# A change to a kernel

A Trainium2 kernel in raw Bass. Each change is traced through the code before it is run; then its result is given, and at the end why.

## The inputs

From the reference program:

~~~python
kernel_name = 'mk_gnn_preln_d2_gnn_r8_91cdb6'
~~~

The reference program's inputs, by name, type and shape:

~~~text
x: float32 [6250, 128]
src: int32 [206250]
dst: int32 [206250]
edge_attr_50: float32 [206250, 50]
edge_type_3: int32 [206250]
node_type_3: int32 [6250]
L0_gnn_emb_table: float32 [3, 128]
L0_gnn_W: float32 [3, 128, 128]
L0_gnn_att_src: float32 [3, 128]
L0_gnn_att_dst: float32 [3, 128]
L0_gnn_bias: float32 [3, 128]
L1_gnn_fW1: float32 [50, 128]
L1_gnn_fb1: float32 [128]
L1_gnn_fW2: float32 [128, 128]
L1_gnn_fb2: float32 [128]
L1_gnn_dW: float32 [128, 128]
L1_gnn_db: float32 [128]
L1_gnn_uW1: float32 [128, 128]
L1_gnn_ub1: float32 [128]
L1_gnn_uW2: float32 [128, 128]
L1_gnn_ub2: float32 [128]
~~~

## The kernel

This version passes the check below. Parts that the changes do not touch are left out, as marked.

~~~python
import numpy as np
import concourse.bass as bass
from concourse import mybir
from contextlib import ExitStack
N, D, NT, RBF = 6250, 128, 3, 50
E = 206250
P = 128
CH = 6
UE = CH * P
SL = 6
NU = -(-E // (UE * SL)) * SL
TURNS = NU // SL
EP = NU * UE
W = 32
KEYS = NT * W
G = 7
TILES = -(-N // P)
GROUPS = TILES // G
GN = G * P
NP = TILES * P
NW = NP + W
PASSES = NP // W
ROW = 132
TQ = NU // 3
SLOPE = 0.2
EPS = 1e-5
BIG = 1e30
assert TILES % G == 0 and TQ <= P and GN // 2 <= 512
fp32, bf16 = mybir.dt.float32, mybir.dt.bfloat16
i32, u16 = mybir.dt.int32, mybir.dt.uint16
ALU, ACT, AX = mybir.AluOpType, mybir.ActivationFunctionType, mybir.AxisListType
def gather(eng, out, table, idx, done):
    eng.indirect_dma_start(out=out, out_offset=None, in_=table[:, :],
                           in_offset=bass.IndirectOffsetOnAxis(ap=idx, axis=0)).then_inc(done, 16)
# ... lines 35 to 51 stand in the diff
        self.base_i = sb("base_i", [P, NU], i32)
        self.wide = sb("wide", [P, 1])
        self.narrow = sb("narrow", [P, 1])
# ... lines 55 to 72 stand in the diff
        lim = ctx.enter_context(nc.sbuf_tensor("lim", [P, 2, NU], fp32))
        col = ctx.enter_context(nc.sbuf_tensor("col", [P, 2, 3], fp32))
        span = ctx.enter_context(nc.sbuf_tensor("span", [P, NU], fp32))
        top = ctx.enter_context(nc.sbuf_tensor("top", [P, 1], fp32))
        ps_t = [ctx.enter_context(nc.psum_tensor(f"ps_t{k}", [P, 512], fp32)) for k in range(2)]
        ps_b = [ctx.enter_context(nc.psum_tensor(f"ps_b{k}", [P, 512], fp32)) for k in range(2)]
        sem = lambda name: ctx.enter_context(nc.semaphore("pe_" + name))
        cst_in, dst_in, typ_in = sem("cst_in"), sem("dst_in"), sem("typ_in")
        lims, turned, cols, spread, steps = sem("lims"), sem("turned"), sem("cols"), sem("spread"), sem("steps")
        block = ctx.enter_context(nc.Block())
        @block.sync
        def _(sp):
            sp.dma_start(h.cst[:, :], a["cst"][:, :]).then_inc(cst_in, 16)
            sp.dma_start(dst_i[:, :, :], a["dst"][:, :, :]).then_inc(dst_in, 16)
            sp.dma_start(typ_i[:, :, :], a["edge_type_3"][:, :, :]).then_inc(typ_in, 16)
        @block.vector
        def _(dve):
            nc.vector.memset(h.sweep[:, :], 0.0)
            dve.wait_ge(dst_in, 16)
            nc.vector.tensor_reduce(out=lim[:, 0, :], in_=dst_i[:, :, :], op=ALU.min, axis=AX.X)
# ... lines 93 to 99 stand in the diff
                                        op=op, axis=AX.X).then_inc(cols, 1)
            dve.wait_ge(spread, 1)
            nc.vector.tensor_copy(h.ubase[:, :], ps_b[0][:, 0:NU]).then_inc(steps, 1)
            dve.wait_ge(steps, 1)
            nc.vector.tensor_tensor(span[:, :], ps_b[1][:, 0:NU], h.ubase[:, :], ALU.subtract).then_inc(steps, 1)
            dve.wait_ge(steps, 2)
            nc.vector.tensor_reduce(out=top[:, :], in_=span[:, :], op=ALU.max, axis=AX.X).then_inc(steps, 1)
# ... lines 107 to 112 left out
        def _(pe):
            pe.wait_ge(cst_in, 16)
            pe.wait_ge(lims, 1)
            for k in range(2):
                for q in range(3):
                    last = nc.tensor.transpose(ps_t[k][0:TQ, q * P:(q + 1) * P], lim[:, k, q * TQ:(q + 1) * TQ], h.ident)
# ... lines 119 to 126 left out
def prepare_nodes(nc, h, a, acc, state, table):
    with ExitStack() as ctx:
        sb = lambda name, shape, dt=fp32: ctx.enter_context(nc.sbuf_tensor("pn_" + name, shape, dt))
        pb = lambda name: ctx.enter_context(nc.psum_tensor("pn_" + name, [P, 1024], fp32))
        sem = lambda name: ctx.enter_context(nc.semaphore("pn_" + name))
        wt, att, emb = sb("wt", [P, NT, D]), sb("att", [P, 2 * NT]), sb("emb", [3, D])
        score = sb("score", [P, 2 * NT])
# ... lines 134 to 137 left out
        x, xc, sq = sb("x", [P, G, D]), sb("xc", [P, G, D]), sb("sq", [P, G, D])
        mean, var = sb("mean", [P, G]), sb("var", [P, G])
        dev, inv = sb("dev", [P, G]), sb("inv", [P, G])
# ... lines 141 to 143 left out
        ps_s = ctx.enter_context(nc.psum_tensor("ps_s", [P, 512], fp32))
        w_in, att_in, emb_in, x_in, nt_in, out_done = sem("w_in"), sem("att_in"), sem("emb_in"), sem("x_in"), sem("nt_in"), sem("out_done")
        sc_ps, sc_ok, x_used, nt_used, onehot, emb_ok = sem("sc_ps"), sem("sc_ok"), sem("x_used"), sem("nt_used"), sem("onehot"), sem("emb_ok")
        n_sum, n_mean, n_cen, n_sq, n_var, n_dev, n_inv = (sem(f"n_{k}") for k in ("sum", "mean", "cen", "sq", "var", "dev", "inv"))
        n_nrm, feat, xt_ps, xt_ok, as_ps, as_ok = sem("n_nrm"), sem("feat"), sem("xt_ps"), sem("xt_ok"), sem("as_ps"), sem("as_ok")
        row_ps, row_out, m_ok, acc_ok, cleared, prep = sem("row_ps"), sem("row_out"), sem("m_ok"), sem("acc_ok"), sem("cleared"), sem("prep")
        eps = sb("eps", [P, 1])
        epsilon, rows_free = sem("epsilon"), sem("rows_free")
        block = ctx.enter_context(nc.Block())
# ... lines 153 to 220 left out
        def _(act):
            act.wait_ge(epsilon, 1)
            act.sem_inc(row_out, 1)
            with act.Fori(0, GROUPS) as g:
                act.wait_ge(n_var, g + 1)
                nc.scalar.activation(dev[:, :], var[:, :], ACT.Sqrt, bias=eps[:, :], scale=1.0 / D).then_inc(n_dev, 1)
                for t in range(NT):
                    act.wait_ge(row_ps, g * NT + t + 1)
                    nc.scalar.copy(state[0:64, t, bass.ds(g * GN, GN)].rearrange("p (k n) -> p k n", k=2),
                                   ps_r[0:64, :].rearrange("p (k n) -> p k n", k=2)[:, :, 0:GN // 2]).then_inc(row_out, 1)
        @block.vector
        def _(dve):
# ... lines 233 to 242 left out
            with dve.Fori(0, GROUPS) as g:
# ... lines 244 to 265 left out
                dve.wait_ge(xt_ps, g + 1)
                dve.wait_ge(acc_ok, g + 1)
                nc.vector.tensor_copy(xt[:, :], ps_x[:, 0:GN]).then_inc(xt_ok, 1)
                dve.wait_ge(as_ps, g + 1)
                nc.vector.tensor_copy(rows[:, :, D:D + NT], ps_s[:, 8:8 + NT * G].rearrange("p (t k) -> p t k", k=NT)).then_inc(as_ok, 1)
                dve.wait_ge(row_out, NT * g + NT + 1)
                nc.vector.scalar_tensor_tensor(out=state[32:64, :, bass.ds(g * GN, GN)], in0=state[32:64, :, bass.ds(g * GN, GN)],
# ... lines 273 to 279 stand in the diff
        ins.then_inc(steps, 1)
        dve.wait_ge(steps, r * STEPS + done[0])
    link(nc.vector.tensor_tensor(h.base[:, :], h.ubase[:, :], h.narrow[:, :].to_broadcast([P, NU]), ALU.mult))
    link(nc.vector.tensor_tensor(h.base[:, :], h.base[:, :], h.sweep[:, :].to_broadcast([P, NU]), ALU.add))
    nc.vector.tensor_copy(h.base_i[:, :], h.base[:, :])
    link(nc.vector.tensor_tensor(rel, h.dst[:, :, :], h.base[:, :].unsqueeze(2).to_broadcast([P, NU, CH]), ALU.subtract))
# ... lines 286 to 295 stand in the diff
    nc.vector.tensor_scalar(h.key[:, :, :], rel, -1.0, None, ALU.add).then_inc(key_ready, 1)
    dve.wait_ge(key_ready, r + 1)
    dve.sem_inc(begun, 1)
def pass_count(eng, h):
    return eng.value_load(h.passes[0:1, 0:1], min_val=1, max_val=PASSES)
def bases(nc, engine, h, first, count):
    return nc.values_load_multi_w_load_instructions(h.base_i[0:1, bass.ds(first, count)], engines=[engine],
# ... lines 303 to 307 left out
def load_indices(sp, a, h, idx, idx_in, gathered, landed, also=lambda r, i, s: None):
# ... lines 309 to 323 left out
    sp.sem_inc(landed, 1)
def gather_units(pool, h, table, xg, width, idx, idx_in, gathered, xg_free, pool_turn):
    with pool.Fori(0, pass_count(pool, h)) as r:
        with pool.Fori(0, TURNS) as i:
            for s in range(SL):
                pool.wait_ge(idx_in[s], 16 * (r * TURNS + i + 1))
                pool.wait_ge(xg_free, (r * TURNS + i) * SL + s + 1)
# ... lines 331 to 340 stand in the diff
        sem = lambda name: ctx.enter_context(nc.semaphore("ae_" + name))
# ... lines 342 to 426 stand in the diff
                    win = bass.ds(base, W)
                    dve.wait_ge(s_sum, n)
                    if not fresh:
                        dve.wait_ge(s_acc, n - 1)
                        dve.wait_ge(s_den, n - 1)
                    nc.vector.tensor_tensor(acc[:, :, win], acc[:, :, win], kv(rescale[:, b, :]), ALU.mult).then_inc(s_scaled, 1)
                    nc.vector.tensor_tensor(state[64:65, :, win], state[64:65, :, win], kv(rescale[64:65, b, :]), ALU.mult).then_inc(s_dscaled, 1)
                def merge_add(n, s, base):
                    b = s % 2
                    win = bass.ds(base, W)
                    dve.wait_ge(s_scaled, n)
# ... lines 438 to 452 stand in the diff
                    for s in range(SL):
                        n, b = (r * TURNS + i) * SL + s + 1, s % 2
                        lag1, lag2 = not (first and s < 1), not (first and s < 2)
                        unit = i * SL + s
# ... lines 457 to 568 stand in the diff
                last.then_inc(s_turned, 1)
                pe.wait_ge(s_ht, g + 1)
                for j in range(G):
# ... lines 572 to 577 stand in the diff
            with act.Fori(0, GROUPS) as g:
                act.wait_ge(s_var, g + 1)
                nc.scalar.activation(dev[:, :], var[:, :], ACT.Sqrt, bias=eps[:, :], scale=1.0 / D).then_inc(s_dev, 1)
                act.wait_ge(s_turned, g + 1)
                nc.scalar.copy(ht[:, :], ps_h[:, 0:GN]).then_inc(s_ht, 1)
                act.wait_ge(s_hd, g + 1)
                act.wait_ge(t_free, g + 1)
# ... lines 585 to 613 stand in the diff
                nc.vector.tensor_tensor(xc[:, :, :], xc[:, :, :], inv[:, :].unsqueeze(2).to_broadcast([P, G, D]), ALU.mult).then_inc(s_nrm, 1)
# ... lines 615 to 621 stand in the diff
        pb = lambda name, n=1024: ctx.enter_context(nc.psum_tensor("ce_" + name, [P, n], fp32))
        sem = lambda name: ctx.enter_context(nc.semaphore("ce_" + name))
        H = UE // 2
        fw1, fb1, fw2, fb2 = sb("fw1", [RBF, D]), sb("fb1", [D, 1]), sb("fw2", [D, D]), sb("fb2", [P, D])
        idx = [sb(f"idx{s}", [P, CH], i32) for s in range(SL)]
        xg = sb("xg", [P, XS, CH, D])
        ea = sb("ea", [RBF, XS, UE])
# ... lines 629 to 631 left out
        rel = sb("rel", [P, NU, CH])
        ps_h = pb("ps_h")
        ps_f = [pb(f"ps_f{b}") for b in range(2)]
        ps_a = [pb(f"ps_a{b}", 512) for b in range(2)]
        idx_in = [sem(f"idx_in{s}") for s in range(SL)]
        sem_landed = sem("landed")
        gathered = [sem(f"gathered{s}") for s in range(XS)]
        ea_in = [sem(f"ea_in{s}") for s in range(XS)]
        (w_in, xg_free, pool_turn, ea_free, steps, key_ready, begun, cleared, s_hid, s_act, s_flt, s_bias, s_hot, s_msg, s_sum, s_acc) = (
            sem("c_" + k) for k in "w_in xg_free pool_turn ea_free steps key_ready begun cleared hid act flt bias hot msg sum acc".split())
        block = ctx.enter_context(nc.Block())
        @block.sync
        def _(sp):
            sp.dma_start(fw1[:, :], a["L1_gnn_fW1"][:, :]).then_inc(w_in, 16)
            sp.dma_start(fb1[:, :], a["L1_gnn_fb1"].rearrange("(f o) -> f o", o=1)).then_inc(w_in, 16)
            sp.dma_start(fw2[:, :], a["L1_gnn_fW2"][:, :]).then_inc(w_in, 16)
            sp.dma_start(fb2[:, :], a["L1_gnn_fb2"].rearrange("(o f) -> o f", o=1).to_broadcast([P, D])).then_inc(w_in, 16)
            def attributes(r, i, s):
                n = (r * TURNS + i) * SL + s + 1
                sp.wait_ge(s_hid, n)
                sp.dma_start(ea[:, s % XS, :], a["edge_attr_50"][:, bass.ds((i * SL + s) * UE, UE)]).then_inc(ea_in[s % XS], 16)
            load_indices(sp, a, h, idx, idx_in, gathered, sem_landed, attributes)
        @block.scalar
        def _(act):
            act.wait_ge(w_in, 64)
            with act.Fori(0, pass_count(act, h)) as r:
                def turn(i, first):
                    for s in range(SL):
                        n, b = (r * TURNS + i) * SL + s + 1, s % 2
                        act.wait_ge(s_hid, n + XS)
                        if not (first and s < 2):
                            act.wait_ge(s_flt, n - 2)
                        nc.scalar.activation(hid[:, b, :].rearrange("p (k e) -> p k e", k=2), ps_h[:, :].rearrange("p (k e) -> p k e", k=2)[:, :, 0:H],
                                             ACT.Silu, bias=fb1[:, :]).then_inc(s_act, 1)
                turns(act, turn)
        @block.gpsimd
        def _(pool):
            gather_units(pool, h, table, xg, D, idx, idx_in, gathered, s_msg, pool_turn)
# ... lines 670 to 680 left out
                def sums(n, s):
                    b = s % 2
                    pe.wait_ge(s_msg, n + XS)
                    for c in range(CH):
                        last = nc.tensor.matmul(ps_a[b][:, 0:W], msg[:, b, c, :], hot[:, b, c, :], start=(c == 0), stop=(c == CH - 1))
                    last.then_inc(s_sum, 1)
# ... lines 687 to 705 left out
        def _(dve):
# ... lines 707 to 711 left out
            with dve.Fori(0, pass_count(dve, h)) as r:
# ... lines 713 to 717 left out
                def messages(n, s, count):
                    b = s % 2
                    dve.wait_ge(s_flt, n)
                    nc.vector.tensor_tensor(flt[:, :, :], ps_f[b][:, 0:CH * D].rearrange("p (c f) -> p c f", c=CH),
                                            fb2[:, :].unsqueeze(1).to_broadcast([P, CH, D]), ALU.add).then_inc(s_bias, 1)
                    dve.wait_ge(s_bias, n)
                    dve.wait_ge(gathered[s % XS], GI * count)
                    nc.vector.tensor_tensor(msg[:, b, :, :], flt[:, :, :], xg[:, s % XS, :, :], ALU.mult).then_inc(s_msg, 1)
# ... lines 726 to 731 left out
                def turn(i, first):
                    back = 0 if first else 2
                    base = bases(nc, mybir.EngineType.DVE, h, i * SL - back, SL + back)
                    for s in range(SL):
                        t = r * TURNS + i
                        n, v = t * SL + s + 1, (s - 1) % SL
                        if not (first and s < 1):
                            one_hot(i * SL + s - 1, v)
                        if not (first and s < 2):
# ... lines 741 to 747 stand in the diff
                one_hot(NU - 1, SL - 1)
                merge(n - 1, SL - 2, base[0], False)
                messages(n, SL - 1, PER * TURNS * (r + 1))
                merge(n, SL - 1, base[1], False)
                dve.wait_ge(s_acc, n)
def finish(nc, h, a, acc, ypre, out):
    with ExitStack() as ctx:
        sb = lambda name, shape, dt=fp32: ctx.enter_context(nc.sbuf_tensor("fi_" + name, shape, dt))
        pb = lambda name: ctx.enter_context(nc.psum_tensor("fi_" + name, [P, 1024], fp32))
        sem = lambda name: ctx.enter_context(nc.semaphore("fi_" + name))
# ... lines 758 to 760 left out
        (w_in, y_in, y_free, out_done, s_u, s_hid, s_v, s_y) = (sem("u_" + k) for k in "w_in y_in y_free out_done u hid v y".split())
        block = ctx.enter_context(nc.Block())
        @block.sync
        def _(sp):
# ... lines 765 to 777 left out
        def _(pe):
            pe.wait_ge(w_in, 64)
            with pe.Fori(0, GROUPS) as g:
                for k in range(2):
                    last = nc.tensor.matmul(ps_u[:, k * 512:k * 512 + GN // 2], w1[:, :], acc[:, bass.ds(g * GN + k * (GN // 2), GN // 2)], start=True, stop=True)
                last.then_inc(s_u, 1)
                pe.wait_ge(s_hid, g + 1)
                for j in range(G):
                    nc.tensor.matmul(ps_y[:, j * P:(j + 1) * P], hid[:, j * P:(j + 1) * P], w2[:, :], start=True, stop=False)
                    last = nc.tensor.matmul(ps_y[:, j * P:(j + 1) * P], h.ones[0:1, :], b2[:, :], start=False, stop=True)
                last.then_inc(s_v, 1)
                pe.wait_ge(s_y, g + 1)
        @block.scalar
        def _(act):
            act.wait_ge(w_in, 64)
            with act.Fori(0, GROUPS) as g:
                act.wait_ge(s_u, g + 1)
                nc.scalar.activation(hid[:, :].rearrange("p (k n) -> p k n", k=2), ps_u[:, :].rearrange("p (k n) -> p k n", k=2)[:, :, 0:GN // 2],
                                     ACT.Silu, bias=b1[:, :]).then_inc(s_hid, 1)
        @block.vector
        def _(dve):
            with dve.Fori(0, GROUPS) as g:
                dve.wait_ge(y_in, 16 * g + 16)
                dve.wait_ge(s_v, g + 1)
                yf = y[:, :, :].rearrange("p t f -> p (t f)")
                nc.vector.tensor_tensor(yf, yf, ps_y[:, 0:GN], ALU.add).then_inc(s_y, 1)
# ... lines 804 to 819 stand in the diff
def kernel(**inputs):
    import concourse.bacc as bacc
    from concourse.bass_utils import run_bass_kernel_spmd
    def padded(v, n, fill):
        return np.concatenate([v, np.full((n - v.shape[0],) + v.shape[1:], fill, v.dtype)])
    def by_unit(v, fill):
# ... lines 826 to 846 left out
~~~

## The check

Each version is built for the chip and then run in the instruction-level simulator with its race detector on. The run must end, and the outputs must be finite and agree with the reference within bounds. A version can fail by a data race, a semaphore race, a deadlock, NaN or inf, wrong values, a read of memory that it has not written, or a refusal by the build. The simulator fills memory that was never written with NaN and refuses most reads of bytes that still belong to an earlier tile.

## Change 1, to the kernel above

~~~diff
--- before.py
+++ after.py
@@ -35,17 +35,14 @@
 class Held:
     def __init__(self, nc, ctx):
         sb = lambda name, shape, dt=fp32: ctx.enter_context(nc.sbuf_tensor(name, shape, dt))
-        self.cst = sb("cst", [P, 7 * P + KEYS])
+        self.cst = sb("cst", [P, 4 * P + KEYS])
         c = self.cst
         self.ident = c[:, 0:P]
         self.ones = c[:, P:2 * P]
-        self.sel_pos = c[:, 2 * P:3 * P]
-        self.sel_neg = c[:, 3 * P:4 * P]
-        self.sel_gap = c[:, 4 * P:5 * P]
-        self.sel_den = c[:, 5 * P:6 * P]
-        self.iota = c[:, 7 * P:7 * P + KEYS]
+        self.less_row32 = c[:, 2 * P:3 * P]
+        self.slope = c[:, 3 * P:4 * P]
+        self.iota = c[:, 4 * P:4 * P + KEYS]
         self.dst = sb("dst", [P, NU, CH], u16)
-        self.typ = sb("typ", [P, NU, CH], bf16)
         self.key = sb("key", [P, NU, CH], bf16)
         self.ubase = sb("ubase", [P, NU])
         self.base = sb("base", [P, NU])
@@ -55,18 +52,14 @@
         self.passes = sb("passes", [P, 1], i32)
         self.sweep = sb("sweep", [P, 1])
 def constants():
-    c = np.zeros((P, 7 * P + KEYS), np.float32)
+    c = np.zeros((P, 4 * P + KEYS), np.float32)
     c[:, 0:P] = np.eye(P)
     c[:, P:2 * P] = 1
-    c[0, 2 * P:3 * P] = 1
     c[32, 2 * P:3 * P] = -1
-    c[0, 3 * P:4 * P] = SLOPE
-    c[32, 3 * P:4 * P] = -1
-    c[32, 4 * P:5 * P] = 1
-    c[64, 5 * P:6 * P] = 1
-    c[:, 7 * P:] = np.arange(KEYS)
+    c[:, 3 * P:4 * P] = SLOPE
+    c[:, 4 * P:] = np.arange(KEYS)
     return c
-def prepare_edges(nc, h, a):
+def prepare_edges(nc, h, a, typ):
     with ExitStack() as ctx:
         dst_i = ctx.enter_context(nc.sbuf_tensor("dst_i", [P, NU, CH], i32))
         typ_i = ctx.enter_context(nc.sbuf_tensor("typ_i", [P, NU, CH], i32))
@@ -93,7 +86,7 @@
             nc.vector.tensor_reduce(out=lim[:, 1, :], in_=dst_i[:, :, :], op=ALU.max, axis=AX.X).then_inc(lims, 1)
             nc.vector.tensor_copy(h.dst[:, :, :], dst_i[:, :, :])
             dve.wait_ge(typ_in, 16)
-            nc.vector.tensor_copy(h.typ[:, :, :], typ_i[:, :, :])
+            nc.vector.tensor_copy(typ[:, :, :], typ_i[:, :, :])
             dve.wait_ge(turned, 1)
             for k, op in enumerate((ALU.min, ALU.max)):
                 nc.vector.tensor_reduce(out=col[0:TQ, k, :], in_=ps_t[k][0:TQ, 0:3 * P].rearrange("u (q p) -> u q p", q=3),
@@ -273,7 +266,7 @@
                                                scalar=SLOPE, in1=state[32:64, :, bass.ds(g * GN, GN)],
                                                op0=ALU.mult, op1=ALU.max).then_inc(m_ok, 1)
 STEPS = 8
-def start_pass(nc, dve, h, r, steps, key_ready, begun, rel, with_type):
+def start_pass(nc, dve, h, r, steps, key_ready, begun, rel, typ=None):
     done = [0]
     def link(ins):
         done[0] += 1
@@ -286,10 +279,10 @@
     link(nc.vector.scalar_tensor_tensor(out=h.sweep[:, :], in0=h.wide[:, :], scalar=float(W), in1=h.sweep[:, :], op0=ALU.mult, op1=ALU.add))
     link(nc.vector.tensor_scalar(h.key[:, :, :], rel, -0.5, None, ALU.is_gt))
     link(nc.vector.scalar_tensor_tensor(out=h.key[:, :, :], in0=rel, scalar=W - 0.5, in1=h.key[:, :, :], op0=ALU.is_lt, op1=ALU.mult))
-    if with_type:
-        link(nc.vector.scalar_tensor_tensor(out=rel, in0=h.typ[:, :, :], scalar=float(W), in1=rel, op0=ALU.mult, op1=ALU.add))
+    if typ is not None:
+        link(nc.vector.scalar_tensor_tensor(out=rel, in0=typ[:, :, :], scalar=float(W), in1=rel, op0=ALU.mult, op1=ALU.add))
     link(nc.vector.scalar_tensor_tensor(out=rel, in0=rel, scalar=1.0, in1=h.key[:, :, :], op0=ALU.add, op1=ALU.mult))
-    if not with_type:
+    if typ is None:
         done[0] += 1
         dve.sem_inc(steps, 1)
     assert done[0] == STEPS
@@ -331,10 +324,10 @@
                 pool.sem_inc(pool_turn, 1)
                 for c in range(CH):
                     gather(pool, xg[:, s % XS, c, 0:width], table, idx[s][:, c:c + 1], gathered[s % XS])
-XS = 3
+XS = 6
 PER = SL // XS
 GI = 16 * CH
-def attention_edges(nc, h, a, acc, state, table):
+def attention_edges(nc, h, a, acc, state, typ, table):
     with ExitStack() as ctx:
         sb = lambda name, shape, dt=fp32: ctx.enter_context(nc.sbuf_tensor("ae_" + name, shape, dt))
         pb = lambda name: ctx.enter_context(nc.psum_tensor("ae_" + name, [P, 512], fp32))
@@ -342,85 +335,98 @@
         idx = [sb(f"idx{s}", [P, CH], i32) for s in range(SL)]
         xg = sb("xg", [P, XS, CH, ROW])
         oh3, pick = sb("oh3", [P, CH, NT], bf16), sb("pick", [P, CH, NT])
-        sc1, sc2 = sb("sc1", [P, 2, CH]), sb("sc2", [P, 2, CH])
+        sc, sc2 = sb("sc", [P, 2, CH]), sb("sc2", [P, 2, CH])
         off = sb("off", [P, 2, CH, KEYS], bf16)
-        masked = sb("masked", [P, CH, KEYS])
+        e = sb("e", [P, 3, CH * KEYS])
+        masked = e[:, 2, :].rearrange("p (c k) -> p c k", c=CH)
+        by_chunk = [e[:, b, :].rearrange("p (c k) -> p c k", c=CH) for b in range(2)]
+        rel = e[:, :, :].rearrange("p a k -> p (a k)")[:, 0:NU * CH].rearrange("p (u c) -> p u c", c=CH)
         high, high_k = sb("high", [P, KEYS]), sb("high_k", [KEYS, 1])
-        z, lift, drop, gap = (sb(k, [64, KEYS]) for k in ("z", "lift", "drop", "gap"))
-        e = sb("e", [P, 2, 2, CH * KEYS])
-        e1, e2 = (e[:, k, :, :].rearrange("p b (c k) -> p b c k", c=CH) for k in range(2))
-        wgt = e2
+        top, rise = sb("top", [64, KEYS]), sb("rise", [64, 2, KEYS])
         rescale = sb("rescale", [P, 2, KEYS])
-        rel = e[:, :, :, :].rearrange("p a b k -> p (a b k)")[:, 0:NU * CH].rearrange("p (u c) -> p u c", c=CH)
         ps_t, ps_z = pb("ps_t"), pb("ps_z")
         ps_c, ps_a, ps_d = ([pb(f"ps_{k}{b}") for b in range(2)] for k in "cad")
         idx_in = [sem(f"idx_in{s}") for s in range(SL)]
-        sem_landed = sem("landed")
         gathered = [sem(f"gathered{s}") for s in range(XS)]
-        xg_free, pool_turn, steps, key_ready, begun, gap_zero = (sem(k) for k in ("xg_free", "pool_turn", "steps", "key_ready", "begun", "gap_zero"))
-        (s_oh, s_pick, s_score, s_off, s_masked, s_high, s_turned, s_highk, s_z, s_zc, s_lift, s_drop, s_gap, s_max,
-         s_c, s_e, s_x, s_wgt, s_sum, s_scaled, s_dscaled, s_acc, s_den) = (sem("s_" + k) for k in (
-             "oh pick score off masked high turned highk z zc lift drop gap max c e x wgt sum scaled dscaled acc den").split())
+        landed, xg_free, pool_turn, steps, key_ready, begun, rise_zero = (
+            sem(k) for k in "landed xg_free pool_turn steps key_ready begun rise_zero".split())
+        (s_oh, s_pick, s_score, s_off, s_masked, s_high, s_turned, s_highk, s_z, s_top, s_new, s_rise, s_max,
+         s_dst, s_c, s_pre, s_sub, s_e, s_wgt, s_sum, s_scaled, s_dscaled, s_acc, s_den) = (sem("s_" + k) for k in (
+             "oh pick score off masked high turned highk z top new rise max dst c pre sub e wgt sum scaled dscaled acc den").split())
         block = ctx.enter_context(nc.Block())
         def kv(ap):
             return ap.rearrange("p (t n) -> p t n", t=NT)
         @block.sync
         def _(sp):
-            load_indices(sp, a, h, idx, idx_in, gathered, sem_landed)
+            load_indices(sp, a, h, idx, idx_in, gathered, landed)
         @block.gpsimd
         def _(pool):
             gather_units(pool, h, table, xg, ROW, idx, idx_in, gathered, xg_free, pool_turn)
         @block.scalar
         def _(act):
             with act.Fori(0, pass_count(act, h)) as r:
+                def exps(n, s):
+                    b = s % 2
+                    act.wait_ge(s_sub, n)
+                    for c in range(CH):
+                        nc.scalar.activation(by_chunk[b][:, c, :], by_chunk[b][:, c, :], ACT.Exp, bias=sc2[:, b, c:c + 1])
+                    nc.scalar.activation(rescale[:, b, :], ps_c[b][:, 2 * KEYS:3 * KEYS], ACT.Exp).then_inc(s_e, 1)
                 def turn(i, first):
                     for s in range(SL):
                         n, b = (r * TURNS + i) * SL + s + 1, s % 2
-                        act.wait_ge(s_c, n)
-                        nc.scalar.activation(rescale[:, b, :], ps_c[b][:, 2 * KEYS:3 * KEYS], ACT.Exp)
+                        if not (first and s < 1):
+                            exps(n - 1, (s - 1) % SL)
                         if not (first and s < 2):
                             act.wait_ge(s_sum, n - 2)
+                        act.wait_ge(s_dst, n)
+                        act.wait_ge(s_score, n)
                         for c in range(CH):
-                            nc.scalar.activation(e1[:, b, c, :], ps_c[b][:, 0:KEYS], ACT.Exp, bias=sc1[:, b, c:c + 1])
-                            last = nc.scalar.activation(e2[:, b, c, :], ps_c[b][:, KEYS:2 * KEYS], ACT.Exp, bias=sc2[:, b, c:c + 1])
-                        last.then_inc(s_e, 1)
+                            last = nc.scalar.activation(by_chunk[b][:, c, :], ps_c[b][:, 0:KEYS], ACT.Relu, bias=sc[:, b, c:c + 1])
+                        last.then_inc(s_pre, 1)
                 turns(act, turn)
+                exps((r + 1) * NU, SL - 1)
         @block.tensor
         def _(pe):
             pe.sem_inc(xg_free, XS)
-            pe.wait_ge(gap_zero, 1)
+            pe.wait_ge(rise_zero, 1)
             with pe.Fori(0, pass_count(pe, h)) as r:
-                def sums(n, s):
-                    b = s % 2
-                    pe.wait_ge(s_wgt, n)
-                    for c in range(CH):
-                        last = nc.tensor.matmul(ps_a[b][:, 0:KEYS], xg[:, s % XS, c, 0:D], wgt[:, b, c, :], start=(c == 0), stop=(c == CH - 1))
-                    last.then_inc(xg_free, 1)
-                    for c in range(CH):
-                        last = nc.tensor.matmul(ps_d[b][64:65, 0:KEYS], h.ones[:, 0:1], wgt[:, b, c, :], start=(c == 0), stop=(c == CH - 1))
-                    last.then_inc(s_sum, 1)
+                def sums(n, s, chunks):
+                    b = s % 2
+                    for c in chunks:
+                        last = nc.tensor.matmul(ps_a[b][:, 0:KEYS], xg[:, s % XS, c, 0:D], by_chunk[b][:, c, :], start=(c == 0), stop=(c == CH - 1))
+                    if CH - 1 in chunks:
+                        last.then_inc(xg_free, 1)
+                        for c in range(CH):
+                            last = nc.tensor.matmul(ps_d[b][64:65, 0:KEYS], h.ones[:, 0:1], by_chunk[b][:, c, :], start=(c == 0), stop=(c == CH - 1))
+                        last.then_inc(s_sum, 1)
                 def turn(i, first):
                     base = bases(nc, mybir.EngineType.PE, h, i * SL, SL)
                     for s in range(SL):
                         n, b = (r * TURNS + i) * SL + s + 1, s % 2
+                        lag1 = not (first and s < 1)
+                        nc.tensor.matmul(kv(ps_c[b][:, 0:KEYS]), h.ones[0:1, :], state[0:1, :, bass.ds(base[s], W)], start=True, stop=True).then_inc(s_dst, 1)
+                        nc.tensor.matmul(kv(ps_c[b][:, KEYS:2 * KEYS]), h.slope[0:1, :], state[0:1, :, bass.ds(base[s], W)], start=True, stop=False)
                         pe.wait_ge(s_high, n)
                         nc.tensor.transpose(ps_t[0:KEYS, 0:P], high[:, :], h.ident).then_inc(s_turned, 1)
                         pe.wait_ge(s_highk, n)
                         nc.tensor.matmul(ps_z[0:65, 0:KEYS], high_k[:, :].to_broadcast([KEYS, 65]), h.ident[0:KEYS, 0:KEYS], start=True, stop=False)
                         nc.tensor.matmul(kv(ps_z[0:65, 0:KEYS]), h.ones[0:1, 0:65], state[0:1, :, bass.ds(base[s], W)], start=False, stop=True).then_inc(s_z, 1)
-                        pe.wait_ge(s_max, n)
-                        nc.tensor.matmul(ps_c[b][:, 2 * KEYS:3 * KEYS], h.sel_gap[0:64, :], gap[:, :], start=True, stop=True)
-                        nc.tensor.matmul(kv(ps_c[b][:, 0:KEYS]), h.sel_pos[0:64, :], state[0:64, :, bass.ds(base[s], W)], start=True, stop=True)
-                        nc.tensor.matmul(kv(ps_c[b][:, KEYS:2 * KEYS]), h.sel_neg[0:64, :], state[0:64, :, bass.ds(base[s], W)], start=True, stop=True).then_inc(s_c, 1)
-                        if not (first and s < 1):
-                            sums(n - 1, (s - 1) % SL)
+                        if lag1:
+                            pe.wait_ge(s_wgt, n - 1)
+                            sums(n - 1, (s - 1) % SL, range(0, CH // 2))
+                        pe.wait_ge(s_rise, n)
+                        nc.tensor.matmul(ps_c[b][:, KEYS:2 * KEYS], h.less_row32[0:64, :], rise[:, 0, :], start=False, stop=True)
+                        nc.tensor.matmul(ps_c[b][:, 2 * KEYS:3 * KEYS], h.less_row32[0:64, :], rise[:, 1, :], start=True, stop=True).then_inc(s_c, 1)
+                        if lag1:
+                            sums(n - 1, (s - 1) % SL, range(CH // 2, CH))
                 pe.wait_ge(key_ready, r + 1)
                 pe.sem_inc(begun, 1)
                 turns(pe, turn)
-                sums((r + 1) * NU, SL - 1)
+                pe.wait_ge(s_wgt, (r + 1) * NU)
+                sums((r + 1) * NU, SL - 1, range(CH))
         @block.vector
         def _(dve):
-            nc.vector.memset(gap[:, :], 0.0).then_inc(gap_zero, 1)
+            nc.vector.memset(rise[:, :, :], 0.0).then_inc(rise_zero, 1)
             with dve.Fori(0, pass_count(dve, h)) as r:
                 def merge_scale(n, s, base, fresh):
                     b = s % 2
@@ -438,15 +444,18 @@
                     nc.vector.tensor_tensor(acc[:, :, win], acc[:, :, win], kv(ps_a[b][:, 0:KEYS]), ALU.add).then_inc(s_acc, 1)
                     dve.wait_ge(s_dscaled, n)
                     nc.vector.tensor_tensor(state[64:65, :, win], state[64:65, :, win], kv(ps_d[b][64:65, 0:KEYS]), ALU.add).then_inc(s_den, 1)
-                def larger(n, s):
+                def less_max(n, s):
+                    b = s % 2
+                    dve.wait_ge(s_c, n)
+                    dve.wait_ge(s_pre, n)
+                    nc.vector.scalar_tensor_tensor(out=by_chunk[b], in0=by_chunk[b], scalar=1.0 - SLOPE,
+                                                   in1=ps_c[b][:, KEYS:2 * KEYS].unsqueeze(1).to_broadcast([P, CH, KEYS]),
+                                                   op0=ALU.mult, op1=ALU.add).then_inc(s_sub, 1)
+                def weights(n, s):
                     b = s % 2
                     dve.wait_ge(s_e, n)
-                    nc.vector.tensor_tensor(e1[:, b, :, :], e1[:, b, :, :], e2[:, b, :, :], ALU.max).then_inc(s_x, 1)
-                def weights(n, s):
-                    b = s % 2
-                    dve.wait_ge(s_x, n)
-                    nc.vector.scalar_tensor_tensor(out=wgt[:, b, :, :].rearrange("p c k -> p (c k)"), in0=off[:, b, :, :].rearrange("p c k -> p (c k)"), scalar=0.0,
-                                                   in1=e1[:, b, :, :].rearrange("p c k -> p (c k)"), op0=ALU.is_equal, op1=ALU.min).then_inc(s_wgt, 1)
+                    nc.vector.scalar_tensor_tensor(out=e[:, b, :], in0=off[:, b, :, :].rearrange("p c k -> p (c k)"), scalar=0.0,
+                                                   in1=e[:, b, :], op0=ALU.is_equal, op1=ALU.min).then_inc(s_wgt, 1)
                 def turn(i, first):
                     back = 0 if first else 2
                     base = bases(nc, mybir.EngineType.DVE, h, i * SL - back, SL + back)
@@ -457,112 +466,129 @@
                         before = base[s + back - 2] if lag2 else None
                         now = base[s + back]
                         keys = h.key[:, bass.ds(unit, 1), :].rearrange("p o c -> p (o c)")
-                        types = h.typ[:, bass.ds(unit, 1), :].rearrange("p o c -> p (o c)")
+                        types = typ[:, bass.ds(unit, 1), :].rearrange("p o c -> p (o c)")
                         nc.vector.tensor_tensor(oh3[:, :, :], types.unsqueeze(2).to_broadcast([P, CH, NT]),
                                                 h.iota[:, 0:NT].unsqueeze(1).to_broadcast([P, CH, NT]), ALU.is_equal).then_inc(s_oh, 1)
-                        nc.vector.tensor_tensor(off[:, b, :, :], h.iota.unsqueeze(1).to_broadcast([P, CH, KEYS]),
-                                                keys.unsqueeze(2).to_broadcast([P, CH, KEYS]), ALU.not_equal).then_inc(s_off, 1)
+                        if lag1:
+                            less_max(n - 1, s - 1)
                         dve.wait_ge(s_oh, n)
                         dve.wait_ge(gathered[s % XS], GI * (PER * (r * TURNS + i) + s // XS + 1))
                         nc.vector.tensor_tensor(pick[:, :, :], oh3[:, :, :], xg[:, s % XS, :, D:D + NT], ALU.mult).then_inc(s_pick, 1)
+                        nc.vector.tensor_tensor(off[:, b, :, :], h.iota.unsqueeze(1).to_broadcast([P, CH, KEYS]),
+                                                keys.unsqueeze(2).to_broadcast([P, CH, KEYS]), ALU.not_equal).then_inc(s_off, 1)
+                        dve.wait_ge(s_pick, n)
+                        nc.vector.tensor_reduce(out=sc[:, b, :], in_=pick[:, :, :], op=ALU.add, axis=AX.X).then_inc(s_score, 1)
                         if lag2:
                             merge_scale(n - 2, s, before, first and s == 2)
-                        dve.wait_ge(s_pick, n)
-                        nc.vector.tensor_reduce(out=sc1[:, b, :], in_=pick[:, :, :], op=ALU.add, axis=AX.X).then_inc(s_score, 1)
+                        dve.wait_ge(s_score, n)
+                        nc.vector.tensor_scalar(sc2[:, b, :], sc[:, b, :], SLOPE, None, ALU.mult)
+                        dve.wait_ge(s_off, n)
+                        nc.vector.scalar_tensor_tensor(out=masked, in0=off[:, b, :, :], scalar=-BIG,
+                                                       in1=sc[:, b, :].unsqueeze(2).to_broadcast([P, CH, KEYS]), op0=ALU.mult, op1=ALU.add).then_inc(s_masked, 1)
                         if lag2:
                             merge_add(n - 2, s, before)
-                        dve.wait_ge(s_score, n)
-                        nc.vector.tensor_scalar(sc2[:, b, :], sc1[:, b, :], SLOPE, None, ALU.mult)
-                        dve.wait_ge(s_off, n)
-                        nc.vector.scalar_tensor_tensor(out=masked[:, :, :], in0=off[:, b, :, :], scalar=-BIG,
-                                                       in1=sc1[:, b, :].unsqueeze(2).to_broadcast([P, CH, KEYS]), op0=ALU.mult, op1=ALU.add).then_inc(s_masked, 1)
                         dve.wait_ge(s_masked, n)
-                        nc.vector.tensor_reduce(out=high[:, :], in_=masked[:, :, :].rearrange("p c k -> p k c"), op=ALU.max, axis=AX.X).then_inc(s_high, 1)
+                        nc.vector.tensor_reduce(out=high[:, :], in_=masked.rearrange("p c k -> p k c"), op=ALU.max, axis=AX.X).then_inc(s_high, 1)
                         if lag1:
-                            larger(n - 1, s - 1)
+                            weights(n - 1, s - 1)
                         dve.wait_ge(s_turned, n)
                         nc.vector.tensor_reduce(out=high_k[:, :], in_=ps_t[0:KEYS, 0:P], op=ALU.max, axis=AX.X).then_inc(s_highk, 1)
-                        if lag1:
-                            weights(n - 1, s - 1)
-                        dve.wait_ge(s_z, n)
-                        nc.vector.tensor_copy(z[32:33, :], ps_z[32:33, 0:KEYS]).then_inc(s_zc, 1)
-                        dve.wait_ge(s_zc, n)
-                        nc.vector.scalar_tensor_tensor(out=lift[32:33, :], in0=z[32:33, :], scalar=SLOPE, in1=z[32:33, :], op0=ALU.mult, op1=ALU.max).then_inc(s_lift, 1)
-                        dve.wait_ge(s_lift, n)
+                        m = state[32:33, :, bass.ds(now, W)]
                         if lag1:
                             dve.wait_ge(s_max, n - 1)
-                        m = state[32:33, :, bass.ds(now, W)]
-                        nc.vector.tensor_tensor(kv(drop[32:33, :]), m, kv(lift[32:33, :]), ALU.subtract).then_inc(s_drop, 1)
-                        dve.wait_ge(s_drop, n)
-                        nc.vector.tensor_scalar(gap[32:33, :], drop[32:33, :], 0.0, None, ALU.min)
-                        nc.vector.tensor_tensor(m, m, kv(lift[32:33, :]), ALU.max).then_inc(s_max, 1)
-                start_pass(nc, dve, h, r, steps, key_ready, begun, rel, True)
+                        dve.wait_ge(s_z, n)
+                        nc.vector.tensor_tensor(kv(top[32:33, :]), kv(ps_z[32:33, 0:KEYS]), m, ALU.max).then_inc(s_top, 1)
+                        dve.wait_ge(s_top, n)
+                        nc.vector.scalar_tensor_tensor(out=rise[32:33, 0, :], in0=ps_z[32:33, 0:KEYS], scalar=SLOPE, in1=top[32:33, :],
+                                                       op0=ALU.mult, op1=ALU.max).then_inc(s_new, 1)
+                        dve.wait_ge(s_new, n)
+                        nc.vector.tensor_tensor(kv(rise[32:33, 1, :]), kv(rise[32:33, 0, :]), m, ALU.subtract).then_inc(s_rise, 1)
+                        dve.wait_ge(s_rise, n)
+                        nc.vector.tensor_tensor(m, m, kv(rise[32:33, 0, :]), ALU.max).then_inc(s_max, 1)
+                start_pass(nc, dve, h, r, steps, key_ready, begun, rel, typ)
                 turns(dve, turn)
                 n = (r + 1) * NU
                 base = bases(nc, mybir.EngineType.DVE, h, NU - 2, 2)
+                less_max(n, SL - 1)
                 merge_scale(n - 1, SL - 2, base[0], False)
                 merge_add(n - 1, SL - 2, base[0])
-                larger(n, SL - 1)
                 weights(n, SL - 1)
                 merge_scale(n, SL - 1, base[1], False)
                 merge_add(n, SL - 1, base[1])
                 dve.wait_ge(s_acc, n)
                 dve.wait_ge(s_den, n)
-def finish_attention(nc, h, a, acc, state, table, ypre):
+def invert_denominators(nc, state, den, rden):
+    part = NT * NP // P
+    flat = lambda t: t.rearrange("t n -> (t n)").rearrange("(p c) -> p c", p=P)
+    with nc.sbuf_tensor("id_v", [P, part], fp32) as v, nc.sbuf_tensor("id_w", [P, part], fp32) as w, \
+            nc.semaphore("id_out") as den_out, nc.semaphore("id_in") as den_in, nc.semaphore("id_inv") as inverted, \
+            nc.semaphore("id_done") as rden_out, nc.Block() as block:
+        @block.sync
+        def _(sp):
+            sp.dma_start(den.rearrange("(o t) n -> o t n", o=1), state[64:65, :, 0:NP]).then_inc(den_out, 16)
+            sp.wait_ge(den_out, 16)
+            sp.dma_start(v[:, :], flat(den)).then_inc(den_in, 16)
+            sp.wait_ge(inverted, 1)
+            sp.dma_start(flat(rden), w[:, :]).then_inc(rden_out, 16)
+            sp.wait_ge(rden_out, 16)
+        @block.vector
+        def _(dve):
+            dve.wait_ge(den_in, 16)
+            nc.vector.reciprocal(w[:, :], v[:, :]).then_inc(inverted, 1)
+def finish_attention(nc, h, a, acc, rden, table, ypre):
     with ExitStack() as ctx:
         sb = lambda name, shape, dt=fp32: ctx.enter_context(nc.sbuf_tensor("fa_" + name, shape, dt))
         pb = lambda name: ctx.enter_context(nc.psum_tensor("fa_" + name, [P, 1024], fp32))
         sem = lambda name: ctx.enter_context(nc.semaphore("fa_" + name))
         w, bias, dw, db = sb("w", [P, NT, D]), sb("bias", [NT, D]), sb("dw", [P, D]), sb("db", [1, D])
-        att = sb("att_sum", [P, NT, GN])
-        x, xc = sb("x", [P, G, D]), sb("xc", [P, G, D])
-        nrm = sb("nrm", [P, G, D])
+        inv_den, att = sb("inv_den", [P, NT, GN]), sb("att_sum", [P, NT, GN])
+        x, xc, sq, nrm, y = (sb(k, [P, G, D]) for k in ("x", "xc", "sq", "nrm", "y"))
         mean, var, dev, inv, eps = sb("mean", [P, G]), sb("var", [P, G]), sb("dev", [P, G]), sb("inv", [P, G]), sb("eps", [P, 1])
         ht = sb("ht", [P, GN])
         hd = sb("hd", [P, G, D])
-        ps_n, ps_o, ps_h, ps_m = pb("ps_n"), pb("ps_o"), pb("ps_h"), pb("ps_m")
-        (w_in, x_in, y_done, t_done, y_free, t_free, epsilon, s_den, s_rden, s_att, s_out, s_x1, s_sum, s_mean, s_cen,
-         s_sq, s_var, s_dev, s_inv, s_nrm, s_relu, s_y, s_turned, s_ht, s_hd, s_hdc) = (sem("f_" + k) for k in (
-             "w_in x_in y_done t_done y_free t_free eps den rden att out x1 sum mean cen sq var dev inv nrm relu y turned ht hd hdc").split())
+        ps_o, ps_h, ps_m = pb("ps_o"), pb("ps_h"), pb("ps_m")
+        (w_in, x_in, d_in, y_done, t_done, y_free, t_free, epsilon, s_att, s_out, s_x1, s_sum, s_mean, s_cen,
+         s_sq, s_var, s_dev, s_inv, s_nrm, s_relu, s_y, s_turned, s_ht, s_hd, s_hdc) = (sem(k) for k in (
+             "w_in x_in d_in y_done t_done y_free t_free eps att out x1 sum mean cen sq var dev inv nrm relu y turned ht hd hdc").split())
         block = ctx.enter_context(nc.Block())
         @block.sync
         def _(sp):
-            sp.sem_inc(y_free, 1)
+            def load_den(g):
+                sp.dma_start(inv_den[:, :, :], rden[:, bass.ds(g * GN, GN)].rearrange("(o t) n -> o t n", o=1).to_broadcast([P, NT, GN])).then_inc(d_in, 16)
+            load_den(0)
             sp.dma_start(w[:, :, :], a["L0_gnn_W"].rearrange("t i o -> i t o")).then_inc(w_in, 16)
             sp.dma_start(bias[:, :], a["L0_gnn_bias"][:, :]).then_inc(w_in, 16)
             sp.dma_start(dw[:, :], a["L1_gnn_dW"][:, :]).then_inc(w_in, 16)
             sp.dma_start(db[:, :], a["L1_gnn_db"].rearrange("(o f) -> o f", o=1)).then_inc(w_in, 16)
-            with sp.Fori(0, GROUPS) as g:
-                sp.wait_ge(y_free, g + 1)
-                sp.dma_start(x[:, :, :], a["x"][bass.ds(g, 1), :, :, :].rearrange("o p t f -> (o p) t f")).then_inc(x_in, 16)
+            sp.dma_start(x[:, :, :], a["x"][0, :, :, :]).then_inc(x_in, 16)
+            with sp.Fori(0, GROUPS - 1) as g:
+                sp.wait_ge(s_att, g + 1)
+                load_den(g + 1)
                 sp.wait_ge(s_y, g + 1)
-                sp.dma_start(ypre[bass.ds(g, 1), :, :, :].rearrange("o p t f -> (o p) t f"), x[:, :, :]).then_inc(y_done, 16)
-                sp.wait_ge(y_done, 16 * g + 16)
-                sp.sem_inc(y_free, 1)
+                sp.dma_start(x[:, :, :], a["x"][bass.ds(g + 1, 1), :, :, :].rearrange("o p t f -> (o p) t f")).then_inc(x_in, 16)
         @block.gpsimd
         def _(pool):
             pool.sem_inc(t_free, 1)
+            pool.sem_inc(y_free, 1)
             with pool.Fori(0, GROUPS) as g:
+                pool.wait_ge(s_y, g + 1)
+                pool.dma_start(ypre[bass.ds(g, 1), :, :, :].rearrange("o p t f -> (o p) t f"), y[:, :, :]).then_inc(y_done, 16)
+                pool.wait_ge(y_done, 16 * g + 16)
+                pool.sem_inc(y_free, 1)
                 pool.wait_ge(s_hdc, g + 1)
                 pool.dma_start(table[bass.ds(g * GN, GN), :].rearrange("(t p) r -> p t r", p=P), hd[:, :, :]).then_inc(t_done, 16)
                 pool.wait_ge(t_done, 16 * g + 16)
                 pool.sem_inc(t_free, 1)
         @block.tensor
         def _(pe):
-            pe.wait_ge(w_in, 64)
-            with pe.Fori(0, GROUPS) as g:
-                for t in range(NT):
-                    pe.wait_ge(s_rden, NT * g + t + 1)
-                    for k in range(2):
-                        last = nc.tensor.matmul(ps_n[:, k * 512:k * 512 + GN // 2], h.sel_den, state[:, t, bass.ds(g * GN + k * (GN // 2), GN // 2)],
-                                                start=True, stop=True)
-                    last.then_inc(s_den, 1)
-                pe.wait_ge(s_att, NT * g + NT)
+            def project(g):
+                pe.wait_ge(s_att, g + 1)
                 for j in range(G):
                     for t in range(NT):
                         nc.tensor.matmul(ps_o[:, j * P:(j + 1) * P], att[:, t, j * P:(j + 1) * P], w[:, t, :], start=(t == 0), stop=False)
                     last = nc.tensor.matmul(ps_o[:, j * P:(j + 1) * P], h.ones[0:NT, :], bias[:, :], start=False, stop=True)
                 last.then_inc(s_out, 1)
+            def messages(g):
                 pe.wait_ge(s_relu, g + 1)
                 for j in range(G):
                     last = nc.tensor.transpose(ps_h[:, j * P:(j + 1) * P], nrm[:, j, :], h.ident)
@@ -572,6 +598,13 @@
                     nc.tensor.matmul(ps_m[:, j * P:(j + 1) * P], ht[:, j * P:(j + 1) * P], dw[:, :], start=True, stop=False)
                     last = nc.tensor.matmul(ps_m[:, j * P:(j + 1) * P], h.ones[0:1, :], db[:, :], start=False, stop=True)
                 last.then_inc(s_hd, 1)
+            pe.wait_ge(w_in, 64)
+            project(0)
+            with pe.Fori(0, GROUPS - 1) as g:
+                pe.wait_ge(s_x1, g + 1)
+                project(g + 1)
+                messages(g)
+            messages(GROUPS - 1)
         @block.scalar
         def _(act):
             act.wait_ge(epsilon, 1)
@@ -585,29 +618,25 @@
                 nc.scalar.copy(hd[:, :, :].rearrange("p t f -> p (t f)"), ps_m[:, 0:GN]).then_inc(s_hdc, 1)
         @block.vector
         def _(dve):
-            dve.sem_inc(s_rden, 1)
-            nc.vector.memset(eps[:, :], EPS).then_inc(epsilon, 1)
-            with dve.Fori(0, GROUPS) as g:
-                for t in range(NT):
-                    dve.wait_ge(s_den, NT * g + t + 1)
-                    nc.vector.reciprocal(att[:, t, :].rearrange("p (k n) -> p k n", k=2),
-                                         ps_n[:, :].rearrange("p (k n) -> p k n", k=2)[:, :, 0:GN // 2]).then_inc(s_rden, 1)
-                    dve.wait_ge(s_rden, NT * g + t + 2)
-                    nc.vector.tensor_tensor(att[:, t, :], acc[:, t, bass.ds(g * GN, GN)], att[:, t, :], ALU.mult).then_inc(s_att, 1)
+            def normalise_sums(g):
+                dve.wait_ge(d_in, 16 * g + 16)
+                nc.vector.tensor_tensor(att[:, :, :], acc[:, :, bass.ds(g * GN, GN)], inv_den[:, :, :], ALU.mult).then_inc(s_att, 1)
+            def layer_norm(g, meanwhile):
                 dve.wait_ge(x_in, 16 * g + 16)
                 dve.wait_ge(s_out, g + 1)
                 xf = x[:, :, :].rearrange("p t f -> p (t f)")
                 nc.vector.tensor_tensor(xf, xf, ps_o[:, 0:GN], ALU.add).then_inc(s_x1, 1)
                 dve.wait_ge(s_x1, g + 1)
                 nc.vector.tensor_reduce(out=mean[:, :], in_=x[:, :, :], op=ALU.add, axis=AX.X).then_inc(s_sum, 1)
+                meanwhile()
                 dve.wait_ge(s_sum, g + 1)
                 nc.vector.tensor_scalar(mean[:, :], mean[:, :], 1.0 / D, None, ALU.mult).then_inc(s_mean, 1)
                 dve.wait_ge(s_mean, g + 1)
                 nc.vector.tensor_tensor(xc[:, :, :], x[:, :, :], mean[:, :].unsqueeze(2).to_broadcast([P, G, D]), ALU.subtract).then_inc(s_cen, 1)
                 dve.wait_ge(s_cen, g + 1)
-                nc.vector.tensor_tensor(nrm[:, :, :], xc[:, :, :], xc[:, :, :], ALU.mult).then_inc(s_sq, 1)
+                nc.vector.tensor_tensor(sq[:, :, :], xc[:, :, :], xc[:, :, :], ALU.mult).then_inc(s_sq, 1)
                 dve.wait_ge(s_sq, g + 1)
-                nc.vector.tensor_reduce(out=var[:, :], in_=nrm[:, :, :], op=ALU.add, axis=AX.X).then_inc(s_var, 1)
+                nc.vector.tensor_reduce(out=var[:, :], in_=sq[:, :, :], op=ALU.add, axis=AX.X).then_inc(s_var, 1)
                 dve.wait_ge(s_dev, g + 1)
                 nc.vector.reciprocal(inv[:, :], dev[:, :]).then_inc(s_inv, 1)
                 dve.wait_ge(s_inv, g + 1)
@@ -615,7 +644,13 @@
                 dve.wait_ge(s_nrm, g + 1)
                 nc.vector.tensor_scalar(nrm[:, :, :], xc[:, :, :], 0.0, None, ALU.max).then_inc(s_relu, 1)
                 dve.wait_ge(s_relu, g + 1)
-                nc.vector.tensor_tensor(x[:, :, :], x[:, :, :], nrm[:, :, :], ALU.add).then_inc(s_y, 1)
+                dve.wait_ge(y_free, g + 1)
+                nc.vector.tensor_tensor(y[:, :, :], x[:, :, :], nrm[:, :, :], ALU.add).then_inc(s_y, 1)
+            nc.vector.memset(eps[:, :], EPS).then_inc(epsilon, 1)
+            normalise_sums(0)
+            with dve.Fori(0, GROUPS - 1) as g:
+                layer_norm(g, lambda: normalise_sums(g + 1))
+            layer_norm(GROUPS - 1, lambda: None)
 def convolution_edges(nc, h, a, acc, table):
     with ExitStack() as ctx:
         sb = lambda name, shape, dt=fp32: ctx.enter_context(nc.sbuf_tensor("ce_" + name, shape, dt))
@@ -741,7 +776,7 @@
                             merge(n - 2, s, base[s + back - 2], first and s == 2)
                         if not (first and s < 1):
                             messages(n - 1, v, PER * t + v // XS + 1 - (PER if s == 0 else 0))
-                start_pass(nc, dve, h, r, steps, key_ready, begun, rel[:, :, :], False)
+                start_pass(nc, dve, h, r, steps, key_ready, begun, rel[:, :, :])
                 turns(dve, turn)
                 n = (r + 1) * NU
                 base = bases(nc, mybir.EngineType.DVE, h, NU - 2, 2)
@@ -804,16 +839,19 @@
 def program(nc, a, out):
     table0 = nc.dram_tensor("table0", (NP, ROW), fp32).ap()
     table1 = nc.dram_tensor("table1", (NP, D), fp32).ap()
+    den = nc.dram_tensor("den", (NT, NP), fp32).ap()
+    rden = nc.dram_tensor("rden", (NT, NP), fp32).ap()
     ypre = nc.dram_tensor("ypre", (GROUPS, P, G, D), fp32).ap()
     with ExitStack() as ctx:
         h = Held(nc, ctx)
-        prepare_edges(nc, h, a)
         with ExitStack() as att:
             acc = att.enter_context(nc.sbuf_tensor("att_acc", [P, NT, NW], fp32))
-            state = att.enter_context(nc.sbuf_tensor("state", [P, NT, NW], fp32))
-            prepare_nodes(nc, h, a, acc, state, table0)
-            attention_edges(nc, h, a, acc, state, table0)
-            finish_attention(nc, h, a, acc, state, table1, ypre)
+            with nc.sbuf_tensor("state", [P, NT, NW], fp32) as state, nc.sbuf_tensor("typ", [P, NU, CH], bf16) as typ:
+                prepare_edges(nc, h, a, typ)
+                prepare_nodes(nc, h, a, acc, state, table0)
+                attention_edges(nc, h, a, acc, state, typ, table0)
+                invert_denominators(nc, state, den, rden)
+            finish_attention(nc, h, a, acc, rden, table1, ypre)
         acc = ctx.enter_context(nc.sbuf_tensor("conv_acc", [P, NW], fp32))
         convolution_edges(nc, h, a, acc, table1)
         finish(nc, h, a, acc, ypre, out)
~~~

### Trace

1. Hunks in order.
- `Held`/`constants`: `cst` shrinks to 4·P+KEYS; `less_row32` (row 32 = −1) and `slope` replace the selectors; `typ` leaves `Held` and becomes an argument.
- `XS` 3 → 6: `xg`, `ea`, `gathered`, `ea_in`, `PER` = 1, in both edge phases.
- `attention_edges`: `e` is [P,3,576]; `by_chunk`, `masked` and `rel` alias it; new `top`, `rise`; new semaphores `s_dst`, `s_pre`, `s_sub`, `s_top`, `s_new`, `s_rise`; `ps_c[b]` gets four matmuls; `sums` is split; the ScalarE and VectorE turns are reordered.
- New `invert_denominators` through DRAM `den`, `rden`.
- `finish_attention`: `inv_den`, `sq`, `y`, `d_in`; loops peeled; the `ypre` store moves to GpSimd.
- `program`: `state` and `typ` are freed before `finish_attention`.

2. Constants. UE = 768, NU = ceil(206250/4608)·6 = 270, TURNS = 45, KEYS = 96, NP = 6272, NW = 6304, GN = 896. `rel` needs 1620 elements; `e` holds 1728. `part` = 18816/128 = 147.

3. SBUF in `attention_edges`, bytes per partition. `acc` + `state` 151296. Held: `cst` 2432, `dst` 3240, `key` 3240, three [P,270] 3240, four scalars 16; `typ` 3240. Phase: `idx` 144, `xg` 19008, `oh3`/`pick` 108, `sc`/`sc2` 96, `off` 2304, `e` 6912, `high` 388, `top` 384, `rise` 768, `rescale` 768. Total 197584. The old version summed likewise: `cst` 3968, `xg` 9504, `masked` 2304, `e` 9216, four [64,96] 1536, total 194608. The new total is about 15,200 under about 208 KiB, the usable size in the Trainium skill, "SBUF — State Buffer".

4. `prepare_edges` now runs with `acc` and `state` live: 151296 + 15408 + 12960 + 2160 + 1108 = 182932. `finish_attention` has no `state`: 75648 + 12168 + 21504 + seven 3584-byte tiles, about 137 KiB. PSUM in the attention phase stays at eight single banks. All fit.

5. Intended arithmetic. For z = dst score + `sc`, leaky(z) = 0.2·z + 0.8·relu(z). `less_max` forms 0.8·relu + `ps_c[b][:, KEYS:2*KEYS]`, and `exps` adds `sc2` = 0.2·`sc`. So columns 96–191 must hold 0.2·dst − new max: the `h.slope` matmul (`start=True, stop=False`) plus the `rise[:, 0, :]` matmul (`start=False`).

6. Does that accumulation survive? Matmuls on bank `ps_c[b]` for one unit, in order: columns 0–95 `start=True`; columns 96–191 `start=True`; columns 96–191 `start=False`; columns 192–287 `start=True`. The Trainium skill, "PSUM — Partial Sum Buffer", states that a first matmul clears the written-bits of the whole bank, and that matmuls complete in program order. The second matmul clears and sets its own bits; nothing between second and third touches this bank (`ps_t`, `ps_z`, `ps_a` are others); the third adds; the fourth clears bits only, after the sum is done. The values are right.

7. `rise`: `memset` covers all 64 partitions, `pe.wait_ge(rise_zero, 1)` precedes its first read, and only row 32 is rewritten. New max = max(0.2·z, max(z, m)); `rise[..,1]` = new − m; times −1 gives `rescale` = exp(m − new). The rewrite of `rise` for unit n+1 follows `less_max(n)` with `dve.wait_ge(s_c, n)`. Each of the new instructions has one PSUM input and one SBUF input on partition 32; legal.

8. Who reads bank `ps_c[b]` while TensorE writes it? Unit n = 1, b = 0. The first matmul raises `s_dst` to 1. ScalarE passes `act.wait_ge(s_dst, n)` and `act.wait_ge(s_score, n)` and issues six Relu activations reading `ps_c[0][:, 0:96]`, all 128 partitions, ending in `s_pre`. TensorE, after `s_dst`, writes `ps_c[0][:, 96:192]` at once (the `slope` matmul carries no increment), then again after `pe.wait_ge(s_rise, n)`, together with columns 192–287.

9. Is any order set between those writes and the Relu reads? TensorE's waits in the turn: `s_high`, `s_highk`, `s_wgt` n−1, `s_rise` n. None is `s_pre` n. Through VectorE: `s_rise` n follows `s_z` n, `s_top`, `s_new`; VectorE has by then waited on `s_pre` n−1 and `s_e` n−1 only, since `less_max(n)` sits in turn n+1. ScalarE waits on neither `s_c` n nor anything after the `slope` matmul. The byte ranges differ (0–383 against 384–1151), but the same PSUM page states that two engines on one bank and quadrant collide even at disjoint columns. For unit 1, 135 and 270 alike, three TensorE writes to the bank stand unordered against six ScalarE reads. In steady state ScalarE starts Relu n only after `exps(n-1)` and `s_sum` n−2, so overlap with the `s_c` matmuls is plausible in time too. In the old code every read followed `act.wait_ge(s_c, n)`; that wait is gone from this read.

10. Reuse of `ps_c[b]` at unit n+2. The `s_dst` matmul has no wait of its own. In turn n+1 TensorE passed `pe.wait_ge(s_wgt, n)`; `weights(n)` waited on `s_e` n, raised by the `rescale` activation, which follows `s_sub` n and thus `s_pre` n. All readers of unit n are done. VectorE's `less_max(n)` and ScalarE's `rescale` read are ordered by `act.wait_ge(s_sub, n)`.

11. `by_chunk[b]`. Relu n writes after `s_sum` n−2; `less_max` after `s_pre`; Exp after `s_sub`; `weights` after `s_e`, which hangs on the later `rescale` activation of a FIFO queue; `sums` after `s_wgt`. At pass start Relu waits on `s_score` n, which follows `key_ready` and so the last use of `rel`. `sc2[:, b]` is written in turn n and read after `s_sub` n from turn n+1, with several waited instructions between.

12. Deadlock? Turn n of VectorE needs `s_pre` n−1 (needs `s_sum` n−3), `s_sum` n−2 (TensorE turn n−1, after `s_rise` n−1), `s_e` n−1 (needs `s_sub` n−1, issued earlier in the turn). All point backwards. `xg_free` starts at 6; the gather for n waits for value n, that is sums of n−6. `gathered` count: 96·(t+1). The preloads of `s_hid` and `s_msg` by XS lie in lines left out.

13. `invert_denominators`: each DMA waits on its predecessor's full 16. Whether padded columns of `state[64:65]` are non-zero is set in lines left out.

14. `finish_attention`. `load_den(g+1)` waits `s_att` g+1; `normalise_sums(g+1)` overwrites `att` after `s_out` g+1; `project(g+1)` overwrites `ps_o` after `s_x1` g+1; `x` reloads after `s_y` g+1; `y` waits `y_free` g+1. `nrm` for g+1 is written after `s_out` g+2, which precedes `messages(g)` on TensorE; the write follows `s_dev` g+2, and ScalarE passed `s_turned` g+1 before that Sqrt, which closes it. `dve.wait_ge(d_in, 16g+16)` has one DMA in flight.

15. Weighing. Space, accumulation bits, semaphore counts and the tail phases close on printed lines. The one open fault is steps 8–9: ScalarE reads bank `ps_c[b]` released by `s_dst` while TensorE's `slope` and `less_row32` matmuls write other columns of that bank with nothing ordering them, from the first unit on. The forecast is a data race in the form of a PSUM bank conflict; a pass remains possible if the detector judges only overlapping bytes or real time overlap.

Verdict before the run: it fails with a data race (chance of passing: 35 in 100).

### Result

The version failed with a data race.

~~~text
PsumBankConflict: PSUM bank conflict (core 0): Activation READ(ae_ps_c0) and the earlier PE WRITE(ae_ps_c0) both use PSUM bank 2, partitions 0-31, and nothing orders them: the earlier instruction is PE instruction #209 and engine Activation is only synchronized with PE instructions through #208.
Prior Instruction I-1032 :  PE Matmult out=[dt.float32@ae_ps_c0_set+96:[[512, 128], [1, 96]]] in=[dt.float32@state_set:R[PE_tmp_1029][[18912, 1], [6304, 3], [1, 32]], dt.float32@cst_set+384:[[608, 1], [1, 128]]] start_tensor_calc=True stop_tensor_calc=False tile_size=(32, 128) tile_position=(0, 0) 
Current Instruction I-709 : ACT Activation wait:S[ae_s_score]>=R[Activation_tmp_705] out=[dt.float32@ae_e_set:[[1728, 128], [1, 96]]] in=[dt.float32@ae_ps_c0_set:[[512, 128], [1, 96]], dt.float32@ae_sc_set:[[12, 128], [1, 1]], 1, 0] func=ActivationFunctionType.Relu 
~~~

## Trying a fix

Steps 8 and 9 found it: PE #209 is the `h.slope` write (`ae_ps_c0_set+96`, `cst_set+384`), and `s_dst` covers only #208. Every write after `s_dst` must follow `s_pre` n, so `slope` moves there.

~~~diff
--- before.py
+++ after.py
@@ -406,5 +406,4 @@
                         lag1 = not (first and s < 1)
                         nc.tensor.matmul(kv(ps_c[b][:, 0:KEYS]), h.ones[0:1, :], state[0:1, :, bass.ds(base[s], W)], start=True, stop=True).then_inc(s_dst, 1)
-                        nc.tensor.matmul(kv(ps_c[b][:, KEYS:2 * KEYS]), h.slope[0:1, :], state[0:1, :, bass.ds(base[s], W)], start=True, stop=False)
                         pe.wait_ge(s_high, n)
                         nc.tensor.transpose(ps_t[0:KEYS, 0:P], high[:, :], h.ident).then_inc(s_turned, 1)
@@ -416,4 +415,6 @@
                             sums(n - 1, (s - 1) % SL, range(0, CH // 2))
                         pe.wait_ge(s_rise, n)
+                        pe.wait_ge(s_pre, n)
+                        nc.tensor.matmul(kv(ps_c[b][:, KEYS:2 * KEYS]), h.slope[0:1, :], state[0:1, :, bass.ds(base[s], W)], start=True, stop=False)
                         nc.tensor.matmul(ps_c[b][:, KEYS:2 * KEYS], h.less_row32[0:64, :], rise[:, 0, :], start=False, stop=True)
                         nc.tensor.matmul(ps_c[b][:, 2 * KEYS:3 * KEYS], h.less_row32[0:64, :], rise[:, 1, :], start=True, stop=True).then_inc(s_c, 1)
~~~

All three later writes to the bank now follow the six Relu reads. The new wait closes no cycle: `s_pre` n needs `s_dst` n, `s_score` n, `s_sub` n−1 and `s_sum` n−2, all issued without this wait. No count, space or sum changes, and the `slope` and `less_row32` matmuls stay adjacent. The remaining risk is a second fault hidden so far, in `invert_denominators`, `finish_attention` or left-out lines. Chance of passing: 77 in 100.

The patched version passed the check.

The run confirms that the bank conflict is gone, in the simulator only: the patched version was not run on a chip. The patch cures the fault with a real order. It gives up the early `h.slope` matmul, which could also have stayed in place with `then_inc(s_dst, 1)` moved onto it, as long as the wait on `s_pre` still stood before the two `h.less_row32` matmuls. The forecast's "stay adjacent" is false: the patch makes those matmuls adjacent.

## Why change 1 failed

The deciding rule comes from the Trainium skill, "PSUM — Partial Sum Buffer": two engines on one bank and 32-partition quadrant collide even at different addresses. In the earlier passing kernel all writes to the bank for a unit preceded `s_c`, and ScalarE read only after `act.wait_ge(s_c, n)`. On a chip the run is harmed when the two accesses overlap in time: that page reports a collision error, status 1004, and that colliding readers mostly get wrong data.

The trace in hindsight. Steps 8 and 9 decided it. The `h.less_row32` writes that they also name were not reported on their own, since the message names one pair only; the wait on `s_pre` in the patched version orders them as well. Three side remarks are false, and none bears on the fault. Step 7 gives each new instruction one PSUM input and one SBUF input, but the subtraction into `rise[32:33, 1, :]` and the maximum into `m` each read two SBUF inputs, both on partition 32, and no PSUM. Step 4's listed terms for `finish_attention` sum to 134408 bytes, about 131 KiB (about 134 KiB with the weights), not 137 KiB; it still fits. The result settles the doubt of step 15: the detector judges bank and ordering, not overlapping bytes. Step 15 says that the semaphore counts and the tail phases close on printed lines, but steps 12 and 13 rested on left-out lines (the `XS` preloads of `s_hid` and `s_msg`, the padded denominators); the patched version leaves that code unaltered and passes in the simulator. The overlap in time in step 9 was a guess, not run.

To carry over. When a change releases a ScalarE or VectorE reader of a PSUM bank before TensorE has finished with that bank, list every matmul into the same bank and quadrant, whatever its columns. Each must be ordered, directly or through other semaphores, either before the reader starts or after it has finished. The same holds for any two accesses from different engines among TensorE, ScalarE and VectorE to one bank and quadrant, reads against reads included.
